# Two-layer graph network: GIN layer, then edge-attention layer with feed-forward block

A Trainium2 kernel in raw Bass, and a series of changes to it. Each change is traced through the code, then its result is given.

The edges are sorted by destination where needed and laid out as 832 steps of up to 128 edges, which three passes walk in 52 rounds of 16 steps. In each pass the Pool engine fills `index_ring` and issues one indirect DMA per step into a slot of `rows_buf`, completing on `s_row[b]`. Passes 0 and 2 multiply the gathered rows by one-hot matrices on the tensor engine, and the vector engine adds the partial sums into `region1` or `region2`; pass 1 forms the attention scores, and the scalar engine weights the values in pass 2. The dense layers between and after the passes run over 7 chunks of 7 node tiles. In the printed lines, the order between engines comes from explicit semaphores such as `s_part`, `s_used`, `s_added` and `s_weighted`.

## The inputs

The reference program's inputs, by name, type and shape:

~~~text
x: float32 [6250, 256]
src: int32 [100000]
dst: int32 [100000]
L0_gnn_W1: float32 [256, 256]
L0_gnn_b1: float32 [256]
L0_gnn_W2: float32 [256, 256]
L0_gnn_b2: float32 [256]
L0_gnn_eps: float32 []
L0_gnn_gamma: float32 [256]
L0_gnn_beta: float32 [256]
L1_gnn_Wq: float32 [256, 256]
L1_gnn_bq: float32 [256]
L1_gnn_Wk: float32 [256, 256]
L1_gnn_bk: float32 [256]
L1_gnn_Wv: float32 [256, 256]
L1_gnn_bv: float32 [256]
L1_gnn_Wskip: float32 [256, 256]
L1_gnn_bskip: float32 [256]
L1_gnn_ln1_g: float32 [256]
L1_gnn_ln1_b: float32 [256]
L1_gnn_W1: float32 [256, 1024]
L1_gnn_b1: float32 [1024]
L1_gnn_W2: float32 [1024, 256]
L1_gnn_b2: float32 [256]
L1_gnn_ln2_g: float32 [256]
L1_gnn_ln2_b: float32 [256]
~~~

## The kernel

This version passes the check below. Parts that the changes do not touch are left out, as marked.

~~~python
from contextlib import ExitStack
import concourse.bass as bass
from concourse import mybir
N_NODES = 6250
N_EDGES = 100000
DIM = 256
HEADS = 4
HEAD_DIM = DIM // HEADS
FF = 4 * DIM
P = 128
TILES = -(-N_NODES // P)
TAIL = N_NODES - (TILES - 1) * P
CHUNK = 7
CHUNKS = TILES // CHUNK
KD = DIM // P
KF = FF // P
EDGE_TILES = -(-N_EDGES // P)
UNROLL = 16
GROUP = UNROLL // 2
STEPS = -(-(EDGE_TILES + TILES - 1) // UNROLL) * UNROLL
ROUNDS = STEPS // UNROLL
STEP_CHUNKS = -(-(STEPS + UNROLL) // P)
STEP_COLS = STEP_CHUNKS * P
LIST_ROWS = STEP_COLS + 1
SORT_ROWS = 125
SORT_COLS = N_EDGES // SORT_ROWS
DST_BITS = (N_NODES - 1).bit_length()
NO_NODE = 8191
ACC_W = DIM + HEADS
WARM_UP = 40
BIG = 1.5e38
EPS = 1e-5
assert SORT_ROWS * SORT_COLS == N_EDGES and SORT_COLS % GROUP == 0
assert CHUNKS * CHUNK == TILES and STEPS + UNROLL <= STEP_COLS
class Count:
    def __init__(self, eng, sem):
        self.eng, self.sem, self.base, self.k, self.j, self.per = eng, sem, 0, 0, None, 0
    def did(self, instruction):
        instruction.then_inc(self.sem, 1)
        self.k += 1
    def value(self):
        return self.base + self.k if self.j is None else self.j * self.per + (self.base + self.k)
    def settle(self):
        self.eng.wait_ge(self.sem, self.value())
    def enter(self, j, per, start=0):
        self.base, self.k, self.j, self.per = self.base + self.k - start * per, 0, j, per
    def leave(self, end):
        assert self.k == self.per, (self.k, self.per)
        self.base, self.k, self.j = self.base + end * self.per, 0, None
def gnn_kernel(nc, x, src, dst, l0, l1, out):
    f32, i32, bf16 = mybir.dt.float32, mybir.dt.int32, mybir.dt.bfloat16
    ALU, ACT, AX = mybir.AluOpType, mybir.ActivationFunctionType, mybir.AxisListType
    ds = bass.ds
    PE, DVE = mybir.EngineType.PE, mybir.EngineType.DVE
    with ExitStack() as ctx:
        def sb(name, shape, dt=f32):
            return ctx.enter_context(nc.sbuf_tensor(name, shape, dt))
        def sem(name):
            return ctx.enter_context(nc.semaphore(name))
        def dram(name, shape, dt=f32):
            return nc.dram_tensor(name, shape, dt, kind="Internal").ap()
        sorted_src = dram("sorted_src", [N_EDGES, 1], i32)
        sorted_dst = dram("sorted_dst", [N_EDGES, 1], i32)
        list_src = dram("list_src", [LIST_ROWS, P], i32)
        list_dst = dram("list_dst", [LIST_ROWS, P], i32)
        list_prev = dram("list_prev", [LIST_ROWS, P], i32)
        list_next = dram("list_next", [LIST_ROWS, P], i32)
        h0_rows = dram("h0_rows", [TILES * P, DIM])
        k_rows = dram("k_rows", [TILES * P, DIM])
        v_rows = dram("v_rows", [TILES * P, DIM])
        x1_rows = dram("x1_rows", [TILES * P, DIM])
        turn_rows = dram("turn_rows", [4, HEADS * STEP_CHUNKS * P])
        edge_pairs = dram("edge_pairs", [N_EDGES, 2], i32)
        region0 = sb("region0", [P, TILES * DIM])
        region1 = sb("region1", [P, TILES * ACC_W])
        region2 = sb("region2", [P, TILES * ACC_W])
        rows_buf = sb("rows_buf", [P, UNROLL * DIM])
        score = sb("score", [P, STEP_COLS * HEADS])
        src_step = sb("src_step", [P, STEP_COLS], mybir.dt.int16)
        dst_step = sb("dst_step", [P, STEP_COLS])
        break_fwd = sb("break_fwd", [P, STEP_COLS], bf16)
        break_rev = sb("break_rev", [P, STEP_COLS], bf16)
# ... lines 83 to 101 left out
        psum = [ctx.enter_context(nc.psum_tensor(f"bank{b}", [P, 512], f32)) for b in range(8)]
        def tiles(region, width=DIM):
            return region[:, 0:TILES * width].rearrange("p (t w) -> p t w", w=width)
        attn = tiles(region2, ACC_W)
        def chunk(region, j, width=DIM, keep=DIM):
            v = region[:, ds(j * (CHUNK * width), CHUNK * width)]
            return v.rearrange("p (t w) -> p t w", w=width)[:, :, 0:keep]
        def tile_of(region, j, u, width=DIM, keep=DIM):
            return region[:, ds(j * (CHUNK * width) + u * width, keep)]
        def col(t, j, u, n=1, stride=1, off=0):
            return t[:, ds(j * (CHUNK * stride) + u * stride + off, n)]
        def bias(n):
            return bias_rows[:, n * DIM:(n + 1) * DIM]
        def bias_over_chunk(n):
            return bias(n).unsqueeze(1).to_broadcast([P, CHUNK, DIM])
        PAIRS = [min(2, CHUNK - t) * DIM for t in range(0, CHUNK, 2)]
        def ln_work(n):
            o = n % 2 * 4 * CHUNK
            return [row_sum[:, o + c * CHUNK:o + (c + 1) * CHUNK] for c in range(4)]
        at = [0]
        def work(n, dt=f32):
            size = n if dt != bf16 else n // 2
            v = region2[:, at[0]:at[0] + size]
            at[0] += size
            return v if dt == f32 else v.bitcast(dt)
# ... lines 127 to 149 left out
        SR = SORT_ROWS
        def sort_work(t, n, width=1, dt=f32):
            v = t[0:SR, n * SORT_COLS:(n + width) * SORT_COLS]
            return v if dt == f32 else v.bitcast(dt)
# ... lines 154 to 170 left out
        SC = STEP_COLS
# ... lines 172 to 179 left out
        inner_fwd = onehot[:, 0:SC // 2].bitcast(bf16)
        inner_rev = onehot_t[:, 0:SC // 2].bitcast(bf16)
        HC = HEADS * STEP_CHUNKS
        LINES = 4 * P + 4 * SC
        sum_t = [region2[0:HC, 0:P], region2[0:HC, P:2 * P],
                 region2[0:STEP_CHUNKS, 2 * P:3 * P], region2[0:STEP_CHUNKS, 3 * P:4 * P]]
        line_val = [region2[0:HEADS, 4 * P + n * SC:4 * P + (n + 1) * SC] for n in range(2)]
        line_brk = [region2[0:HEADS, 4 * P + (2 + n) * SC:4 * P + (3 + n) * SC] for n in range(2)]
        line_out = [score[0:HEADS, n * SC:(n + 1) * SC] for n in range(2)]
        score3 = score[:, :].rearrange("p (s h) -> p s h", h=HEADS)
        TURNS = [(h, c, min(4, STEP_CHUNKS - c)) for h in range(HEADS) for c in range(0, STEP_CHUNKS, 4)]
        rows = rows_buf[:, :].rearrange("p (b w) -> p b w", w=DIM)
        w1_gin = rows_buf[:, 0:KD * DIM].rearrange("p (k n) -> p k n", k=KD)
        w2_gin = rows_buf[:, KD * DIM:2 * KD * DIM].rearrange("p (k n) -> p k n", k=KD)
        w_proj = rows_buf[:, 2 * KD * DIM:2 * KD * DIM + KD * 4 * DIM].rearrange("p (k n) -> p k n", k=KD)
        w_up = rows_buf[:, 0:KD * FF].rearrange("p (k n) -> p k n", k=KD)
        w_down = rows_buf[:, KD * FF:KD * FF + KF * DIM].rearrange("p (k n) -> p k n", k=KF)
        kv_stage = score[:, :].rearrange("p (t w) -> p t w", w=2 * DIM)
        z_ring = score[:, 0:CHUNK * DIM].rearrange("p (t w) -> p t w", w=DIM)
        h_ring = z_ring
# ... lines 200 to 203 left out
        BANKS = {0: CHUNK, 1: 1, 2: 1, 3: 1, 4: 4, 5: 2, 6: 2}
# ... lines 205 to 223 left out
        s_sort = sem("sort_steps")
        s_first = sem("first_destinations_loaded")
        s_left = sem("left_masks_ready")
        s_stair = sem("staircase_summed")
        s_index = sem("row_indices_ready")
        s_rowload = sem("edge_rows_gathered")
        s_sideload = sem("neighbour_rows_gathered")
        s_tables = sem("row_tables_ready")
        s_turned = sem("tables_turned")
        s_steps = sem("step_tables_ready")
        s_offsets = sem("tile_offsets_ready")
        s_weighted = sem("values_weighted")
        s_hready = sem("ffn_input_ready")
        s_sums = sem("row_ends_ready")
        s_sumturn = sem("row_ends_turned")
        s_log = sem("exponents_ready")
        s_eps = sem("eps_loaded")
        s_bias = sem("biases_loaded")
        s_zero1 = sem("aggregate_zeroed")
        s_stats = [sem(f"layernorm_stats_ready{n}") for n in range(5)]
        s_var = [sem(f"layernorm_variance_ready{n}") for n in range(5)]
        s_std = [sem(f"layernorm_deviation_ready{n}") for n in range(5)]
        s_rstd = [sem(f"layernorm_rstd_ready{n}") for n in range(5)]
        s_norm = [sem(f"normalised{n}") for n in range(5)]
        s_h0 = sem("h0_stored")
        s_ring = sem("indices_copied")
        s_row = [sem(f"row_gathered{b}") for b in range(UNROLL)]
        s_used = [sem(f"row_used{n}") for n in range(3)]
        s_hot = [sem(f"onehot_ready{n}") for n in range(3)]
        s_part = [sem(f"partial_ready{n}") for n in range(3)]
        s_added = [sem(f"partial_added{n}") for n in range(3)]
        s_flip = sem("onehot_turned")
        s_flipped = sem("onehot_t_ready")
        s_z = sem("z_ready")
        s_h1 = sem("h1_ready")
        s_res1 = sem("h1_kept")
        s_up = [sem(f"stage_psum_ready{n}") for n in range(8)]
        s_ev = [sem(f"stage_evacuated{n}") for n in range(8)]
        s_xr = sem("x_reloaded")
        s_tail = sem("x_tail_zeroed")
# ... lines 264 to 279 left out
        TAIL_ZERO, PADS, IOTAS, FIRST_PAD = 1, 4, 6, 7
# ... lines 281 to 289 left out
        block = ctx.enter_context(nc.Block())
        def node_tiles(engine_type, j, half):
            _, v = nc.values_load_multi_w_load_instructions(
                node_tile[0:1, ds(j * UNROLL + half * GROUP, GROUP)], engines=[engine_type], min_val=0,
                max_val=TILES - 1, skip_runtime_bounds_check_because="the table is clamped to the tile count")
            return v
        def if_unsorted(eng, engine_type):
            eng.wait_ge(s_flag, 1)
            _, v = nc.values_load_multi_w_load_instructions(
                unsorted, engines=[engine_type], min_val=0, max_val=1,
                skip_runtime_bounds_check_because="a comparison's result")
            return eng.If(v[0])
        @block.sync
        def _(sp):
            def load_x_chunk(region, s, j):
                sp.dma_start(chunk(region, j),
                             x[ds(j * (CHUNK * P), CHUNK * P), :].rearrange("(t p) f -> p t f", p=P)).then_inc(s, 16)
            def load_x_tail(region, s):
                sp.dma_start(region[0:TAIL, (TILES - 1) * DIM:TILES * DIM], x[(TILES - 1) * P:N_NODES, :]).then_inc(s, 16)
            def load_x_last(region, s):
                t0 = (CHUNKS - 1) * CHUNK
                full = region[:, t0 * DIM:(TILES - 1) * DIM].rearrange("p (t w) -> p t w", w=DIM)
                sp.dma_start(full, x[t0 * P:(TILES - 1) * P, :].rearrange("(t p) f -> p t f", p=P)).then_inc(s, 16)
# ... lines 313 to 325 left out
            with sp.Fori(0, CHUNKS) as j:
                sp.wait_ge(s_norm[0], j + 1)
                sp.nop(nofuse=True)
                sp.dma_start(h0_rows[ds(j * (CHUNK * P), CHUNK * P), :].rearrange("(t p) f -> p t f", p=P),
                             chunk(region0, j)).then_inc(s_h0, 16)
            sp.wait_ge(s_part[0], STEPS)
            def w_view(w):
                return w.rearrange("(k p) n -> p k n", p=P)
# ... lines 334 to 356 left out
            def store_x1(c):
                sp.wait_ge(s_x1, c + 1)
                sp.nop(nofuse=True)
                sp.dma_start(x1_rows[ds(c * (CHUNK * P), CHUNK * P), :].rearrange("(t p) f -> p t f", p=P),
                             chunk(region2, c)).then_inc(s_x1st, 16)
# ... lines 362 to 372 left out
            for n in range(2):
                sp.dma_start(turn_rows[n, :].rearrange("(r p) -> r p", p=P), sum_t[n]).then_inc(s_rowdma, 16)
                sp.dma_start(turn_rows[2 + n, 0:SC].rearrange("(r p) -> r p", p=P), sum_t[2 + n]).then_inc(s_rowdma, 16)
            sp.wait_ge(s_rowdma, 64)
            for n in range(2):
                sp.dma_start(line_val[n], turn_rows[n, :].rearrange("(h s) -> h s", h=HEADS)).then_inc(s_rowdma, 16)
                sp.dma_start(line_brk[n], turn_rows[2 + n, 0:SC].partition_broadcast(HEADS)).then_inc(s_rowdma, 16)
            sp.wait_ge(s_carry, 1)
            for n in range(2):
                sp.dma_start(turn_rows[n, :].rearrange("(h s) -> h s", h=HEADS), line_out[n]).then_inc(s_rowdma, 16)
            sp.wait_ge(s_rowdma, 160)
            for n in range(2):
                sp.dma_start(sum_t[n], turn_rows[n, :].rearrange("(r p) -> r p", p=P)).then_inc(s_rowdma, 16)
            sp.wait_ge(s_part[2], STEPS)
            sp.dma_start(w_up, l1["W1"].rearrange("(k p) n -> p k n", p=P)).then_inc(s_wload, 16)
            sp.dma_start(w_down, l1["W2"].rearrange("(k p) n -> p k n", p=P)).then_inc(s_wload, 16)
            sp.wait_ge(s_x1st, 16 * CHUNKS)
            with sp.Fori(0, CHUNKS) as j:
                sp.wait_ge(s_res, j + 1)
                sp.nop(nofuse=True)
                sp.dma_start(chunk(region2, j),
                             x1_rows[ds(j * (CHUNK * P), CHUNK * P), :].rearrange("(t p) f -> p t f", p=P)).then_inc(s_x1, 16)
                sp.wait_ge(s_x1, j * 16 + (CHUNKS + 16))
                sp.nop(nofuse=True)
# ... lines 397 to 409 left out
        def _(pool):
            tail_from = TAIL // 32 * 32
            def constant(instruction, n):
                instruction.then_inc(s_const, 1)
                pool.wait_ge(s_const, n)
# ... lines 415 to 421 left out
            with if_unsorted(pool, mybir.EngineType.Pool):
                pool.dma_start(src_here, src.rearrange("(p c) -> p c", c=SORT_COLS)).then_inc(s_srcload, 16)
                with pool.Fori(0, DST_BITS) as bit:
                    pool.wait_ge(s_place, bit + 1)
                    pool.nop(nofuse=True)
                    with pool.Fori(0, SORT_COLS // GROUP) as g:
                        n = bit * (SORT_COLS // GROUP) + g
                        pool.tensor_copy(pair_stage, rows_buf[0:SR, ds(g * (2 * GROUP), 2 * GROUP)].bitcast(i32)).then_inc(s_stage, 1)
                        pool.wait_ge(s_stage, n * 2 + 1)
                        pool.tensor_copy(place_stage, rows_buf[0:SR, ds(g * GROUP + 4 * SORT_COLS, GROUP)].bitcast(i32)).then_inc(s_stage, 1)
                        pool.wait_ge(s_stage, n * 2 + 2)
                        pool.nop(nofuse=True)
# ... lines 434 to 444 left out
            with pool.Else():
                for to, fr in ((sorted_src, src), (sorted_dst, dst)):
                    pool.dma_start(to.rearrange("(a b) o -> a (b o)", a=16), fr.rearrange("(a b) -> a b", a=16)).then_inc(s_sorted, 16)
            pool.memset(region1[:, 0:TILES * ACC_W], 0.0).then_inc(s_zero1, 1)
            pool.wait_ge(s_zero1, 1)
            pool.wait_ge(s_index, 1)
            pool.wait_ge(s_lists, 16 * 13)
            for table, rows_out, s in ((list_src, row_src, s_rowload), (list_dst, row_dst, s_rowload),
                                       (list_prev, row_prev, s_sideload), (list_next, row_next, s_sideload)):
                for c in range(STEP_CHUNKS):
                    pool.indirect_dma_start(rows_out[:, c * P:(c + 1) * P], None, table,
                                            bass.IndirectOffsetOnAxis(ap=edge_tile_i[:, c:c + 1], axis=0)).then_inc(s, 16)
            def gather(n, table, used, ahead=lambda: None):
                def group(j, half, first):
                    g0 = half * GROUP
                    if not first:
                        pool.wait_ge(used, j * UNROLL + (g0 + GROUP - UNROLL))
                    pool.tensor_copy(index_ring[:, g0:g0 + GROUP],
                                     src_step[:, ds(j * UNROLL + g0, GROUP)]).then_inc(s_ring, 1)
                    pool.wait_ge(s_ring, j * 2 + (2 * ROUNDS * n + half + 1))
                    pool.nop(nofuse=True)
                    for b in range(g0, g0 + GROUP):
                        pool.indirect_dma_start(rows[:, b, :], None, table,
                                                bass.IndirectOffsetOnAxis(ap=index_ring[:, b:b + 1], axis=0)).then_inc(s_row[b], 16)
                group(0, 0, True)
                group(0, 1, True)
                ahead()
                with pool.Fori(1, ROUNDS) as j:
                    group(j, 0, False)
                    group(j, 1, False)
            pool.wait_ge(s_steps, 2)
            pool.wait_ge(s_h0, 16 * CHUNKS)
            gather(0, h0_rows, s_part[0])
            pool.wait_ge(s_up[1], TILES)
            pool.memset(region2[tail_from:P, (TILES - 1) * DIM:TILES * DIM], 0.0).then_inc(s_tail, 1)
# ... lines 480 to 482 left out
            gather(1, k_rows, s_used[1])
            pool.wait_ge(s_part[1], STEPS)
            pool.wait_ge(s_used[1], STEPS)
            def zero_sums():
                pool.memset(region2[:, LINES:TILES * ACC_W], 0.0).then_inc(s_zero2, 1)
                pool.wait_ge(s_sumturn, 2)
                pool.memset(region2[:, 0:LINES], 0.0).then_inc(s_zero2, 1)
                pool.wait_ge(s_zero2, 2)
            gather(2, v_rows, s_part[2], zero_sums)
        @block.scalar
        def _(act):
# ... lines 494 to 511 left out
            for t, s, to, fr, n, pad in spans:
                tf, sf = flat(t), flat(s)
                act.dma_start(tf[to:to + n], sf[fr:fr + n]).then_inc(s_lists, 16)
                end = to + n
                whole = (total - end) // P * P
# ... lines 517 to 526 left out
            def norm_tile(dest, source, func, j, u):
                return act.activation(dest, tile_of(source, j, u), func, scale=col(rstd, j, u), bias=col(neg_mean, j, u))
            def norm_factors(n):
                act.wait_ge(s_var[n], 1)
                act.activation(variance, variance, ACT.Sqrt).then_inc(s_std[n], 1)
                act.wait_ge(s_rstd[n], 1)
            def deviation(n, c):
                act.wait_ge(s_var[n], c + 1)
                act.activation(ln_work(n)[2], ln_work(n)[2], ACT.Sqrt).then_inc(s_std[n], 1)
            def apply_norm(n, c):
                act.wait_ge(s_rstd[n], c + 1)
                for u in range(CHUNK):
                    last = norm_tile(tile_of(region0, c, u), region0, ACT.Identity, c, u)
                last.then_inc(s_norm[n], 1)
            def normalise(n, source, func):
                norm_factors(n)
                with act.Fori(0, CHUNKS) as j:
                    for u in range(CHUNK):
                        last = norm_tile(tile_of(region0, j, u), source, func, j, u)
                    last.then_inc(s_norm[n], 1)
            normalise(0, region0, ACT.Relu)
            def evacuate_transposed(n, dest):
                with act.Fori(0, CHUNKS) as j:
                    for u in range(CHUNK):
                        act.wait_ge(s_up[n], j * CHUNK + (CHUNK + u + 1))
                        act.activation(tile_of(dest, j, u), psum[u][:, 0:DIM], ACT.Copy).then_inc(s_ev[n], 1)
            act.wait_ge(s_bias, 16 * 9)
            evacuate_transposed(0, region2)
            def hidden(c, u):
                act.wait_ge(s_up[1], c * CHUNK + (u + 1))
                act.wait_ge(s_up[2], c * CHUNK + (u + 1))
                for k in range(KD):
                    last = act.activation(u_ring[:, u, k * P:(k + 1) * P], psum[0][:, k * P:(k + 1) * P],
                                          ACT.Relu, bias=bias_cols[:, k:k + 1])
                last.then_inc(s_ev[1], 1)
            def evacuate_h1_t(c, u):
                act.wait_ge(s_up[3], c * CHUNK + (CHUNK + u + 1))
                act.wait_ge(s_up[4], c * (2 * CHUNK) + (2 * u + 2))
                act.activation(h1t_ring[:, u, :], psum[2][:, 0:DIM], ACT.Copy).then_inc(s_ev[3], 1)
            def h1_chunk(c):
                act.wait_ge(s_rstd[2], c + 1)
                act.wait_ge(s_res1, c + 1)
                for u in range(CHUNK):
                    act.wait_ge(s_up[3], c * CHUNK + (u + 1))
                    norm_tile(h1_ring[:, u, :], region2, ACT.Relu, c, u).then_inc(s_h1, 1)
# ... lines 572 to 589 left out
            with act.Fori(0, ROUNDS) as j:
                for u in range(UNROLL):
                    act.wait_ge(s_flip, j * UNROLL + (u + 1))
                    o = u % 4 * P
                    act.activation(onehot_t[:, o:o + P], psum[4 + u % 2][:, 0:P], ACT.Copy).then_inc(s_flipped, 1)
            act.wait_ge(s_carry, 1)
            for n, v in enumerate((l1["b2"], l1["ln1_g"], l1["ln1_b"], l1["ln2_g"], l1["ln2_b"])):
                act.dma_start(bias(n), row(v)).then_inc(s_bias, 16)
            for h in range(HEADS):
                act.wait_ge(s_log, h + 1)
                act.activation(score_rows[:, h * SC:(h + 1) * SC], fwd[:, h * SC:(h + 1) * SC], ACT.Exp,
                               scale=HEAD_DIM ** -0.5).then_inc(s_exp, 1)
            act.wait_ge(s_smev, len(TURNS))
            with act.Fori(0, ROUNDS) as j:
                for u in range(UNROLL):
                    act.wait_ge(s_row[u], j * 16 + (32 * ROUNDS + 16))
                    for h in range(HEADS):
                        part = rows[:, u, h * HEAD_DIM:(h + 1) * HEAD_DIM]
                        last = act.activation(part, part, ACT.Copy, scale=score[:, ds(j * (UNROLL * HEADS) + u * HEADS + h, 1)])
                    last.then_inc(s_weighted, 1)
            def evacuate_h_t(c):
                for p, w in enumerate(PAIRS):
                    act.wait_ge(s_up[5], c * len(PAIRS) + (len(PAIRS) + p + 1))
                    act.activation(region1[:, ds(c * (CHUNK * DIM) + 2 * p * DIM, w)], psum[6 + p % 2][:, 0:w],
                                   ACT.Copy).then_inc(s_ev[5], 1)
            def gelu(c, u):
                act.wait_ge(s_gup, c * CHUNK + (u + 1))
                act.wait_ge(s_up[6], c * CHUNK + (u + 1 + (u == 0)))
                for f in range(KF):
                    last = act.activation(gelu_t[u % 2][:, f, :], psum[2 * (u % 2) + f // 4][:, f % 4 * P:(f % 4 + 1) * P],
                                          ACT.Gelu, bias=bias_cols[:, KD + f:KD + f + 1])
                last.then_inc(s_gelu, 1)
            def ffn_chunk(j, first=False, last=False):
                for u in range(CHUNK):
                    gelu(j, u)
# ... lines 625 to 645 left out
        def _(pe):
# ... lines 647 to 652 left out
            pe.wait_ge(s_descents, 1)
            mm(psum[0][0:1, 0:1], sort_cols[:, 0:1], ones_f[:, 0:1], start=True, stop=True).then_inc(s_check, 1)
            with if_unsorted(pe, PE):
                with pe.Fori(0, DST_BITS) as bit:
                    pe.wait_ge(s_digits, bit + 1)
                    ends = digits_before[:, SORT_COLS - 1:SORT_COLS]
                    mm(psum[0][0:SR, 0:1], earlier, ends, start=True, stop=True)
                    mm(psum[0][0:SR, 1:2], ones_f, ends, start=True, stop=True).then_inc(s_prefix, 1)
            pe.wait_ge(s_left, STEP_CHUNKS)
            left3 = left.rearrange("p (c s) -> p c s", c=STEP_CHUNKS)
            half = SC // 2
            for b in range(2):
                for c in range(STEP_CHUNKS):
                    last = mm(psum[b][0:1, 0:half], ones[:, 0:1], left3[:, c, b * half:(b + 1) * half],
                              start=c == 0, stop=c == STEP_CHUNKS - 1)
            for o in range(STEP_CHUNKS):
                for c in range(STEP_CHUNKS):
                    last = mm(psum[2][:, o:o + 1], left3[:, c, o * P:(o + 1) * P], ones[:, 0:1],
                              start=c == 0, stop=c == STEP_CHUNKS - 1)
            last.then_inc(s_stair, 1)
            pe.wait_ge(s_tables, 1)
            for n, t in enumerate((src_f, dst_f)):
                for c in range(STEP_CHUNKS):
                    last = nc.tensor.transpose(psum[3 + 2 * n + c // 4][:, c % 4 * P:(c % 4 + 1) * P], t[:, c * P:(c + 1) * P], ident[:, :])
            last.then_inc(s_turned, 1)
            def sum_pass(n):
                pe.wait_ge(s_steps, 2)
                if n == 0:
                    pe.wait_ge(s_row[0], 16)
                else:
                    pe.wait_ge(s_weighted, 1)
                for _ in range(WARM_UP):
                    mm(psum[7][:, 0:P], ident[:, :], ident[:, :], start=True, stop=True)
                with pe.Fori(0, ROUNDS) as j:
                    for u in range(UNROLL):
                        o = u % 4 * P
                        pe.wait_ge(s_hot[n], j * UNROLL + (u + 1))
                        if n == 0:
                            pe.wait_ge(s_row[u], j * 16 + 16)
                        else:
                            pe.wait_ge(s_weighted, j * UNROLL + (u + 1))
                        pe.wait_ge(s_added[n], j * UNROLL + (u + 1))
                        last = mm(psum[u % 4][:, 0:DIM], onehot[:, o:o + P], rows[:, u, :], start=True, stop=True)
                        if n == 2:
                            last = mm(psum[u % 4][:, DIM:ACC_W], onehot[:, o:o + P],
                                      score[:, ds(j * (UNROLL * HEADS) + u * HEADS, HEADS)], start=True, stop=True)
                        last.then_inc(s_part[n], 1)
            sum_pass(0)
            def transpose_tile(dest, place):
                for k in range(KD):
                    last = nc.tensor.transpose(dest[:, k * P:(k + 1) * P], place[:, k * P:(k + 1) * P], ident[:, :])
                return last
            def transpose_stage(n, ring, ready):
                with pe.Fori(0, CHUNKS) as j:
                    for u in range(CHUNK):
                        pe.wait_ge(ready, j * CHUNK + (u + 1))
                        pe.wait_ge(s_ev[n], j * CHUNK + (u + 1))
                        transpose_tile(psum[u], ring[:, u, :]).then_inc(s_up[n], 1)
                pe.wait_ge(s_ev[n], TILES + BANKS[n])
            pe.wait_ge(s_added[0], STEPS + 4)
            transpose_stage(0, z_ring, s_z)
            pe.wait_ge(s_wload, 16 * 6)
            def hidden(c, u):
                pe.wait_ge(s_ev[1], c * CHUNK + (u + 1))
                for f in range(KD):
                    for k in range(KD):
                        last = mm(psum[0][:, f * P:(f + 1) * P], w1_gin[:, k, f * P:(f + 1) * P],
                                  region2[:, ds(c * (CHUNK * DIM) + (u * DIM + k * P), P)], start=k == 0, stop=k == KD - 1)
                last.then_inc(s_up[1], 1)
            def layer_out(c, u):
                pe.wait_ge(s_ev[1], c * CHUNK + (u + 1 + BANKS[1]))
                pe.wait_ge(s_ev[2], c * CHUNK + (u + 1))
                for k in range(KD):
                    last = mm(psum[1][:, 0:DIM], u_ring[:, u, k * P:(k + 1) * P], w2_gin[:, k, :],
                              start=k == 0, stop=k == KD - 1)
                last.then_inc(s_up[2], 1)
            def turn_h1(c, u):
                pe.wait_ge(s_h1, c * CHUNK + (u + 1))
                pe.wait_ge(s_ev[3], c * CHUNK + (u + 1))
                transpose_tile(psum[2], h1_ring[:, u, :]).then_inc(s_up[3], 1)
            def project_half(c, u, side):
                pe.wait_ge(s_ev[3], c * CHUNK + (u + 1 + BANKS[3]))
                pe.wait_ge(s_ev[4], c * (2 * CHUNK) + (2 * u + side + 1 + 2 * (u == 0)))
                for k in range(KD):
                    last = mm(psum[4 + u % 2 * 2 + side][:, :], h1t_ring[:, u, k * P:(k + 1) * P],
                              w_proj[:, k, side * 2 * DIM:(side + 1) * 2 * DIM], start=k == 0, stop=k == KD - 1)
                last.then_inc(s_up[4], 1)
# ... lines 740 to 755 left out
            def flip(j, u):
                pe.wait_ge(s_hot[1], j * UNROLL + (u + 1))
                o = u % 4 * P
                nc.tensor.transpose(psum[4 + u % 2][:, 0:P], onehot[:, o:o + P], ident[:, :]).then_inc(s_flip, 1)
            flip(0, 0)
            with pe.Fori(0, ROUNDS) as j:
                for h in range(2):
                    tile = node_tiles(PE, j, h)
                    for u in range(h * GROUP, (h + 1) * GROUP):
                        flip(j, u + 1)
                        pe.wait_ge(s_flipped, j * UNROLL + (u + 1))
                        pe.wait_ge(s_used[0], j * UNROLL + (u + 1))
                        o = u % 4 * P
                        mm(psum[6 + u % 2][:, 0:DIM], onehot_t[:, o:o + P], region2[:, ds(tile[u - h * GROUP] * DIM, DIM)],
                           start=True, stop=True).then_inc(s_part[1], 1)
            pe.wait_ge(s_used[1], STEPS)
            for b, (h, c0, n) in enumerate(TURNS):
                for c in range(n):
# ... lines 774 to 790 left out
            sum_pass(2)
            pe.wait_ge(s_added[2], STEPS + 4)
            def turn_h(c):
                pe.wait_ge(s_hready, c + 1)
                for p, w in enumerate(PAIRS):
                    pe.wait_ge(s_ev[5], c * len(PAIRS) + (p + 1))
                    for q in range(w // DIM):
                        last = transpose_tile(psum[6 + p % 2][:, q * DIM:(q + 1) * DIM], h_ring[:, 2 * p + q, :])
                    last.then_inc(s_up[5], 1)
            def up(c, u):
                pe.wait_ge(s_gelu, c * CHUNK + (u + 1 + (u == 0)))
                for f in range(KF):
                    for k in range(KD):
                        last = mm(psum[2 * (u % 2) + f // 4][:, f % 4 * P:(f % 4 + 1) * P], w_up[:, k, f * P:(f + 1) * P],
                                  region1[:, ds(c * (CHUNK * DIM) + (u * DIM + k * P), P)], start=k == 0, stop=k == KD - 1)
                last.then_inc(s_gup, 1)
            def down(c, u):
                pe.wait_ge(s_gelu, c * CHUNK + (u + 3))
                pe.wait_ge(s_ev[6], c * CHUNK + (u + 1 + (u == 0)))
                for f in range(KF):
                    last = mm(psum[4 + u % 2][:, 0:DIM], gelu_t[u % 2][:, f, :], w_down[:, f, :], start=f == 0, stop=f == KF - 1)
                last.then_inc(s_up[6], 1)
# ... lines 813 to 827 left out
        def _(dve):
# ... lines 829 to 893 left out
            def stats(n, region, j, u):
                dve.bn_stats(col(bn6, j, u, 6, 6), tile_of(region, j, u)).then_inc(s_stats[n], 1)
# ... lines 896 to 935 left out
            def stats_of_x(c):
                dve.wait_ge(s_x[c], 16 if c < CHUNKS - 1 else 32)
                for u in range(CHUNK):
                    stats(0, region0, c, u)
# ... lines 940 to 948 left out
            for c in range(STEP_CHUNKS):
                dve.tensor_scalar(left[:, c * SC:(c + 1) * SC], iota_step, leave[:, c:c + 1], None, ALU.is_gt).then_inc(s_left, 1)
            for c in range(4, CHUNKS - 1):
                stats_of_x(c)
# ... lines 953 to 988 left out
                mine.did(dve.tensor_tensor(differs, row_dst, other, ALU.not_equal))
                mine.settle()
                mine.did(dve.scalar_tensor_tensor(out_brk[:, :], differs, -BIG, valid, ALU.mult, ALU.mult))
                mine.settle()
            dve.wait_ge(s_offsets, 1)
            def make_onehot(n, j, u):
                o = u % 4 * P
                dve.tensor_scalar(onehot[:, o:o + P], iota_row[:, :], dst_step[:, ds(j * UNROLL + u, 1)], None,
                                  ALU.is_equal).then_inc(s_hot[n], 1)
            AHEAD = 3
            def add_partial(n, region, at, j, u):
                dve.wait_ge(s_part[n], j * UNROLL + (u + 1))
                dve.wait_ge(s_added[n], j * UNROLL + (u + 4))
                w = ACC_W if n == 2 else DIM
                acc = region[:, ds(at, w)]
                dve.tensor_tensor(acc, acc, psum[u % 4][:, 0:w], ALU.add).then_inc(s_added[n], 1)
            dve.wait_ge(s_zero1, 1)
            for u in range(AHEAD):
                make_onehot(0, 0, u)
            with dve.Fori(0, ROUNDS) as j:
                for h in range(2):
                    tile = node_tiles(DVE, j, h)
                    for u in range(h * GROUP, (h + 1) * GROUP):
                        make_onehot(0, j, u + AHEAD)
                        add_partial(0, region1, tile[u - h * GROUP] * ACC_W, j, u)
            dve.wait_ge(s_eps, 16)
            dve.wait_ge(s_bias, 16 * 9)
            dve.wait_ge(s_added[0], STEPS + 4)
            mine.did(dve.tensor_scalar(eps_gin[:, 1:2], eps_gin[:, 0:1], 1.0, None, ALU.add))
            mine.settle()
            with dve.Fori(0, CHUNKS) as j:
                for u in range(CHUNK):
                    dve.wait_ge(s_up[0], j * CHUNK + (u + 1))
                    dve.scalar_tensor_tensor(z_ring[:, u, :], tile_of(region0, j, u), eps_gin[:, 1:2],
                                             tile_of(region1, j, u, ACC_W), ALU.mult, ALU.add).then_inc(s_z, 1)
            dve.wait_ge(s_h0, 16 * CHUNKS)
            dve.wait_ge(s_z, TILES)
            def add_layer_out(c, u):
                dve.wait_ge(s_up[2], c * CHUNK + (CHUNK + u + 1))
                dve.tensor_tensor(tile_of(region0, c, u), tile_of(region0, c, u), psum[1][:, 0:DIM],
                                  ALU.add).then_inc(s_ev[2], 1)
# ... lines 1030 to 1040 left out
            def dense_dve(j, network=False, norms=False, project=False):
# ... lines 1042 to 1050 left out
                for u in range(CHUNK):
                    if norms:
# ... lines 1053 to 1056 left out
                        if u == 3:
                            dve.wait_ge(s_norm[1], (j - 1) + 1)
                            mine.did(dve.tensor_tensor(chunk(region0, j - 1), chunk(region0, j - 1), bias_over_chunk(1), ALU.mult))
                            mine.settle()
                            mine.did(dve.tensor_tensor(chunk(region0, j - 1), chunk(region0, j - 1), bias_over_chunk(2), ALU.add))
                        if u == 4:
                            mine.settle()
                            dve.wait_ge(s_xr, j * 16 if network else 16 * (CHUNKS + 1))
                            dve.scalar_tensor_tensor(chunk(region2, j - 1), chunk(region0, j - 1), 0.0, chunk(region2, j - 1),
                                                     ALU.max, ALU.add).then_inc(s_x1, 1)
# ... lines 1067 to 1087 left out
            with dve.Fori(0, ROUNDS) as j:
                for u in range(UNROLL + 1):
                    if u < UNROLL:
                        make_onehot(1, j, u + AHEAD)
                        dve.wait_ge(s_row[u], j * 16 + (16 * ROUNDS + 16))
                        dve.wait_ge(s_part[1], j * UNROLL + (u + 1))
                        dve.tensor_tensor(rows[:, u, :], rows[:, u, :], psum[6 + u % 2][:, 0:DIM], ALU.mult).then_inc(s_used[0], 1)
                    if u:
                        dve.wait_ge(s_used[0], j * UNROLL + (u + 2))
                        dve.tensor_reduce(score[:, ds(j * (UNROLL * HEADS) + (u - 1) * HEADS, HEADS)],
                                          rows[:, u - 1, :].rearrange("p (h d) -> p h d", h=HEADS), AX.X,
                                          ALU.add).then_inc(s_used[1], 1)
            lanes = lambda v: v.rearrange("p (c l) -> p c l", l=P)
            dve.wait_ge(s_flipped, STEPS)
            dve.wait_ge(s_flip, STEPS + 1)
            dve.wait_ge(s_part[1], STEPS)
            for inner, reset, brk, lane in ((inner_fwd, reset_fwd, break_fwd, 0), (inner_rev, reset_rev, break_rev, P - 1)):
                mine.did(dve.memset(inner, 1.0))
                mine.did(dve.tensor_copy(reset, brk[:, :]))
                mine.settle()
                mine.did(dve.memset(lanes(inner)[:, :, lane], 0.0))
                mine.did(dve.memset(lanes(reset)[:, :, lane], -BIG))
# ... lines 1110 to 1161 left out
            dve.wait_ge(s_zero2, 2)
            for u in range(AHEAD):
                make_onehot(2, 0, u)
            with dve.Fori(0, ROUNDS) as j:
                for h in range(2):
                    tile = node_tiles(DVE, j, h)
                    for u in range(h * GROUP, (h + 1) * GROUP):
                        make_onehot(2, j, u + AHEAD)
                        add_partial(2, region2, tile[u - h * GROUP] * ACC_W, j, u)
            dve.wait_ge(s_added[2], STEPS + 4)
            mine.did(dve.tensor_scalar(denom[:, :].rearrange("p (t h) -> p t h", h=HEADS), attn[:, :, DIM:ACC_W], 1e-16, None, ALU.add))
            mine.settle()
            mine.did(dve.reciprocal(denom[:, :], denom[:, :]))
            mine.settle()
            dve.wait_ge(s_bias, 16 * 14)
            def take_sums(c):
                sums = chunk(region2, c, ACC_W)
                by_head = sums.rearrange("p t (h d) -> p t h d", h=HEADS)
                w = denom[:, ds(c * (CHUNK * HEADS), CHUNK * HEADS)].rearrange("p (t h) -> p t h", h=HEADS)
                mine.did(dve.tensor_tensor(by_head, by_head, w.unsqueeze(3).to_broadcast([P, CHUNK, HEADS, HEAD_DIM]), ALU.mult))
                mine.settle()
                dve.tensor_tensor(chunk(region0, c), chunk(region0, c), sums, ALU.add).then_inc(s_res, 1)
            def input_variance(c):
                dve.wait_ge(s_res, c + 1)
                for u in range(CHUNK):
                    stats(3, region0, c, u)
                ln_variance(3, c)
            def ffn_input(c):
                dve.wait_ge(s_norm[3], c + 1)
                mine.did(dve.tensor_tensor(chunk(region0, c), chunk(region0, c), bias_over_chunk(1), ALU.mult))
                mine.settle()
                dve.wait_ge(s_up[5], c * len(PAIRS) + len(PAIRS))
                dve.tensor_tensor(h_ring, chunk(region0, c), bias_over_chunk(2), ALU.add).then_inc(s_hready, 1)
            def keep_input(c):
                dve.wait_ge(s_hready, c + 1)
                mine.did(dve.tensor_tensor(chunk(region0, c), h_ring, bias_over_chunk(0), ALU.add))
            def add_ffn(c, u):
                y = tile_of(region0, c, u)
                dve.wait_ge(s_up[6], c * CHUNK + (u + 3))
                dve.tensor_tensor(y, y, psum[4 + u % 2][:, 0:DIM], ALU.add).then_inc(s_ev[6], 1)
                dve.wait_ge(s_ev[6], c * CHUNK + (u + 3))
                stats(4, region0, c, u)
            def gain(c):
                dve.wait_ge(s_norm[4], c + 1)
                mine.did(dve.tensor_tensor(chunk(region0, c), chunk(region0, c), bias_over_chunk(3), ALU.mult))
            def offset_and_x1(c):
                mine.settle()
                mine.did(dve.tensor_tensor(chunk(region0, c), chunk(region0, c), bias_over_chunk(4), ALU.add))
                mine.settle()
                dve.wait_ge(s_x1, c * 16 + (CHUNKS + 16))
                dve.tensor_tensor(chunk(region0, c), chunk(region0, c), chunk(region2, c), ALU.add).then_inc(s_y, 1)
            def ffn_chunk(j, first=False, last=False):
                mine.settle()
                for u in range(CHUNK):
# ... lines 1216 to 1252 left out
_NAMES = ["x", "src", "dst", "L0_gnn_W1", "L0_gnn_b1", "L0_gnn_W2", "L0_gnn_b2", "L0_gnn_eps", "L0_gnn_gamma",
# ... lines 1254 to 1256 left out
def kernel(**inputs):
# ... lines 1258 to 1262 left out
    for name in _NAMES:
# ... lines 1264 to 1267 left out
        aps[name] = nc.dram_tensor("in_" + name, a.shape, mybir.dt.from_np(a.dtype), kind="ExternalInput").ap()
    out = nc.dram_tensor("out_0", (N_NODES, DIM), mybir.dt.float32, kind="ExternalOutput").ap()
# ... lines 1270 to 1275 left out
~~~

## The check

Each version is built for the chip and then run in the instruction-level simulator with its race detector on. The run must end, and the outputs must be finite and agree with the reference within bounds. A version can fail by a data race (a PSUM bank conflict among them), a semaphore race, a deadlock, NaN or inf, wrong values, a read of memory that it has not written, or a refusal by the build. The simulator fills memory that was never written with NaN and refuses most reads of bytes that still belong to an earlier tile.

## Change 1, to the kernel above

~~~diff
--- before.py
+++ after.py
@@ -19,6 +19,8 @@
 GROUP = UNROLL // 2
 STEPS = -(-(EDGE_TILES + TILES - 1) // UNROLL) * UNROLL
 ROUNDS = STEPS // UNROLL
+EDGE_ROUNDS = -(-EDGE_TILES // UNROLL)
+HALVES = 2 * EDGE_ROUNDS
 STEP_CHUNKS = -(-(STEPS + UNROLL) // P)
 STEP_COLS = STEP_CHUNKS * P
 LIST_ROWS = STEP_COLS + 1
@@ -186,6 +188,13 @@
         line_val = [region2[0:HEADS, 4 * P + n * SC:4 * P + (n + 1) * SC] for n in range(2)]
         line_brk = [region2[0:HEADS, 4 * P + (2 + n) * SC:4 * P + (3 + n) * SC] for n in range(2)]
         line_out = [score[0:HEADS, n * SC:(n + 1) * SC] for n in range(2)]
+        def row_table(n, cols):
+            return score[0:1, n * SC:n * SC + cols].bitcast(i32)
+        src_tile = score[:, 0:SC].bitcast(i32)
+        tiles_come, rows_at, left_after, group_first = row_table(1, SC), row_table(2, SC), row_table(3, HALVES), \
+            score[0:1, 3 * SC + HALVES:3 * SC + 2 * HALVES].bitcast(i32)
+        edge_src = rows_buf[:, 0:SC].bitcast(i32)
+        edge_src_f = rows_buf[:, SC:2 * SC]
         score3 = score[:, :].rearrange("p (s h) -> p s h", h=HEADS)
         TURNS = [(h, c, min(4, STEP_CHUNKS - c)) for h in range(HEADS) for c in range(0, STEP_CHUNKS, 4)]
         rows = rows_buf[:, :].rearrange("p (b w) -> p b w", w=DIM)
@@ -230,6 +239,12 @@
         s_sideload = sem("neighbour_rows_gathered")
         s_tables = sem("row_tables_ready")
         s_turned = sem("tables_turned")
+        s_edgeload = sem("edge_tiles_loaded")
+        s_edgef = sem("edge_sources_cast")
+        s_edgeturned = sem("edge_sources_turned")
+        s_srctile = sem("pass0_tables_ready")
+        s_come = sem("edge_tiles_come")
+        s_nextidx = sem("pass0_indices_copied")
         s_steps = sem("step_tables_ready")
         s_offsets = sem("tile_offsets_ready")
         s_weighted = sem("values_weighted")
@@ -244,14 +259,15 @@
         s_var = [sem(f"layernorm_variance_ready{n}") for n in range(5)]
         s_std = [sem(f"layernorm_deviation_ready{n}") for n in range(5)]
         s_rstd = [sem(f"layernorm_rstd_ready{n}") for n in range(5)]
-        s_norm = [sem(f"normalised{n}") for n in range(5)]
+        s_norm = {n: sem(f"normalised{n}") for n in (0, 1, 3, 4)}
         s_h0 = sem("h0_stored")
-        s_ring = sem("indices_copied")
+        s_ring = sem("first_indices_copied")
+        s_ahead = sem("next_indices_copied")
         s_row = [sem(f"row_gathered{b}") for b in range(UNROLL)]
-        s_used = [sem(f"row_used{n}") for n in range(3)]
+        s_used = [sem(f"row_used{n}") for n in range(2)]
         s_hot = [sem(f"onehot_ready{n}") for n in range(3)]
         s_part = [sem(f"partial_ready{n}") for n in range(3)]
-        s_added = [sem(f"partial_added{n}") for n in range(3)]
+        s_added = {n: sem(f"partial_added{n}") for n in (0, 2)}
         s_flip = sem("onehot_turned")
         s_flipped = sem("onehot_t_ready")
         s_z = sem("z_ready")
@@ -550,6 +566,15 @@
                     for u in range(CHUNK):
                         act.wait_ge(s_up[n], j * CHUNK + (CHUNK + u + 1))
                         act.activation(tile_of(dest, j, u), psum[u][:, 0:DIM], ACT.Copy).then_inc(s_ev[n], 1)
+            act.wait_ge(s_srctile, 1)
+            with act.Fori(0, EDGE_ROUNDS - 1) as j:
+                for half in range(2):
+                    _, left_count = nc.values_load_multi_w_load_instructions(
+                        left_after[0:1, ds(j * 2 + half, 1)], engines=[mybir.EngineType.Activation], min_val=1,
+                        max_val=STEPS, skip_runtime_bounds_check_because="the table is clamped to the step count")
+                    act.wait_ge(s_part[0], left_count[0])
+                    act.activation(index_ring[:, half * GROUP:(half + 1) * GROUP],
+                                   src_tile[:, ds(j * UNROLL + (UNROLL + half * GROUP), GROUP)], ACT.Copy).then_inc(s_nextidx, 1)
             act.wait_ge(s_bias, 16 * 9)
             evacuate_transposed(0, region2)
             def hidden(c, u):
@@ -602,7 +627,7 @@
             act.wait_ge(s_smev, len(TURNS))
             with act.Fori(0, ROUNDS) as j:
                 for u in range(UNROLL):
-                    act.wait_ge(s_row[u], j * 16 + (32 * ROUNDS + 16))
+                    act.wait_ge(s_row[u], j * 16 + (16 * (EDGE_ROUNDS + ROUNDS) + 16))
                     for h in range(HEADS):
                         part = rows[:, u, h * HEAD_DIM:(h + 1) * HEAD_DIM]
                         last = act.activation(part, part, ACT.Copy, scale=score[:, ds(j * (UNROLL * HEADS) + u * HEADS + h, 1)])
@@ -670,6 +695,11 @@
                     last = mm(psum[2][:, o:o + 1], left3[:, c, o * P:(o + 1) * P], ones[:, 0:1],
                               start=c == 0, stop=c == STEP_CHUNKS - 1)
             last.then_inc(s_stair, 1)
+            pe.wait_ge(s_edgef, 1)
+            for c in range(STEP_CHUNKS):
+                last = nc.tensor.transpose(psum[5 + c // 4][:, c % 4 * P:(c % 4 + 1) * P], edge_src_f[:, c * P:(c + 1) * P], ident[:, :])
+            last.then_inc(s_edgeturned, 1)
+            pe.wait_ge(s_srctile, 1)
             pe.wait_ge(s_tables, 1)
             for n, t in enumerate((src_f, dst_f)):
                 for c in range(STEP_CHUNKS):
@@ -685,14 +715,21 @@
                     mm(psum[7][:, 0:P], ident[:, :], ident[:, :], start=True, stop=True)
                 with pe.Fori(0, ROUNDS) as j:
                     for u in range(UNROLL):
+                        if n == 0 and u % GROUP == 0:
+                            (come, places) = (nc.values_load_multi_w_load_instructions(
+                                t[0:1, ds(j * UNROLL + u, GROUP)], engines=[PE], min_val=low, max_val=high,
+                                skip_runtime_bounds_check_because="the tables follow from the staircase")[1]
+                                for t, low, high in ((tiles_come, 1, EDGE_ROUNDS * UNROLL), (rows_at, 0, (UNROLL - 1) * DIM)))
                         o = u % 4 * P
                         pe.wait_ge(s_hot[n], j * UNROLL + (u + 1))
                         if n == 0:
-                            pe.wait_ge(s_row[u], j * 16 + 16)
+                            pe.wait_ge(s_come, come[u % GROUP])
+                            values = rows_buf[:, ds(places[u % GROUP], DIM)]
                         else:
                             pe.wait_ge(s_weighted, j * UNROLL + (u + 1))
+                            values = rows[:, u, :]
                         pe.wait_ge(s_added[n], j * UNROLL + (u + 1))
-                        last = mm(psum[u % 4][:, 0:DIM], onehot[:, o:o + P], rows[:, u, :], start=True, stop=True)
+                        last = mm(psum[u % 4][:, 0:DIM], onehot[:, o:o + P], values, start=True, stop=True)
                         if n == 2:
                             last = mm(psum[u % 4][:, DIM:ACC_W], onehot[:, o:o + P],
                                       score[:, ds(j * (UNROLL * HEADS) + u * HEADS, HEADS)], start=True, stop=True)
~~~

The change makes `sum_pass(0)` take row places and wait counts from tables in `score`, has the scalar engine refill `index_ring`, adds transposes of `edge_src_f`, and revises semaphores. Two things are to be checked: whether `s_edgef`, `s_srctile` and `s_come` are each raised to every value waited for, and whether the `s_row[u]` thresholds before value weighting match the gathers that `gather` issues.

`s_edgef`, `s_srctile` and `s_come` are created by this diff, so every line that names them stands in it. `s_edgef` occurs in its declaration and in `pe.wait_ge(s_edgef, 1)`; `s_srctile` in its declaration and two waits for 1; `s_come` in its declaration and one wait. No `then_inc` takes any of the three, so all stay at 0.

The tensor engine stops at `pe.wait_ge(s_edgef, 1)`, after raising `s_stair`. The transposes that raise `s_turned` and the whole of `sum_pass(0)` stand behind it, so `s_part[0]` stays 0. The sync engine needs it at 832, `add_partial` needs 1, and round 1 of Pool's `gather(0, h0_rows, s_part[0])` needs 8. The scalar engine cannot pass `act.wait_ge(s_srctile, 1)`.

Each `gather` call issues 52 DMAs per slot, so round `j` of pass 2 completes at 1680 + 16j. The new threshold is 16 * (49 + 52) + 16 = 1632 plus 16j, three rounds early. That second fault is never met, because its loop stands behind the `s_srctile` wait. The kernel deadlocks.

Verdict: it deadlocks.

Result: the version deadlocked.

~~~text
DeadlockException: Deadlock detected!
simulate(): machine quiescent with 23 timeline(s) still parked — deadlock:
  core 0 I-1205: parked on SemWait { wait: SyncWait { sync_type: semaphore, id: 144, ant_name: Some("pass0_tables_ready"), wait_mode: sem_ge_imm, wait_value: Some(1), wait_reg: None }, receive_overhead_ns: 4 }
  core 0 I-2928: parked on DeviceAcquire { device: Engine { engine: PE, component: WAIT_STAGE }, role: OTHER, parts: DeviceParts { mask: 65535, mode: 0 } }
  core 0 I-2928: parked on SemWait { wait: SyncWait { sync_type: semaphore, id: 142, ant_name: Some("edge_sources_cast"), wait_mode: sem_ge_imm, wait_value: Some(1), wait_reg: None }, receive_overhead_ns: 29 }
  core 0 I-2929: parked on DeviceAcquire { device: Engine { engine: PE, component: WAIT_STAGE }, role: OTHER, parts: DeviceParts { mask: 65535, mode: 0 } }
[cut]
~~~

## Change 2, to the kernel above

~~~diff
--- before.py
+++ after.py
@@ -246,7 +246,8 @@
         s_rstd = [sem(f"layernorm_rstd_ready{n}") for n in range(5)]
         s_norm = [sem(f"normalised{n}") for n in range(5)]
         s_h0 = sem("h0_stored")
-        s_ring = sem("indices_copied")
+        s_ring = sem("first_indices_copied")
+        s_ahead = sem("next_indices_copied")
         s_row = [sem(f"row_gathered{b}") for b in range(UNROLL)]
         s_used = [sem(f"row_used{n}") for n in range(3)]
         s_hot = [sem(f"onehot_ready{n}") for n in range(3)]
@@ -457,15 +458,18 @@
             def gather(n, table, used, ahead=lambda: None):
                 def group(j, half, first):
                     g0 = half * GROUP
-                    if not first:
+                    if first:
+                        pool.tensor_copy(index_ring[:, g0:g0 + GROUP], src_step[:, g0:g0 + GROUP]).then_inc(s_ring, 1)
+                        pool.wait_ge(s_ring, 2 * n + half + 1)
+                    else:
                         pool.wait_ge(used, j * UNROLL + (g0 + GROUP - UNROLL))
-                    pool.tensor_copy(index_ring[:, g0:g0 + GROUP],
-                                     src_step[:, ds(j * UNROLL + g0, GROUP)]).then_inc(s_ring, 1)
-                    pool.wait_ge(s_ring, j * 2 + (2 * ROUNDS * n + half + 1))
+                        pool.wait_ge(s_ahead, j * 2 + (2 * ROUNDS * n + half - 1))
                     pool.nop(nofuse=True)
                     for b in range(g0, g0 + GROUP):
                         pool.indirect_dma_start(rows[:, b, :], None, table,
                                                 bass.IndirectOffsetOnAxis(ap=index_ring[:, b:b + 1], axis=0)).then_inc(s_row[b], 16)
+                if n:
+                    pool.wait_ge(s_ahead, 2 * ROUNDS * n)
                 group(0, 0, True)
                 group(0, 1, True)
                 ahead()
@@ -995,6 +999,10 @@
                 o = u % 4 * P
                 dve.tensor_scalar(onehot[:, o:o + P], iota_row[:, :], dst_step[:, ds(j * UNROLL + u, 1)], None,
                                   ALU.is_equal).then_inc(s_hot[n], 1)
+            def next_indices(j, half):
+                g0 = half * GROUP
+                dve.tensor_copy(index_ring[:, g0:g0 + GROUP],
+                                src_step[:, ds(j * UNROLL + (UNROLL + g0), GROUP)]).then_inc(s_ahead, 1)
             AHEAD = 3
             def add_partial(n, region, at, j, u):
                 dve.wait_ge(s_part[n], j * UNROLL + (u + 1))
@@ -1011,6 +1019,7 @@
                     for u in range(h * GROUP, (h + 1) * GROUP):
                         make_onehot(0, j, u + AHEAD)
                         add_partial(0, region1, tile[u - h * GROUP] * ACC_W, j, u)
+                    next_indices(j, h)
             dve.wait_ge(s_eps, 16)
             dve.wait_ge(s_bias, 16 * 9)
             dve.wait_ge(s_added[0], STEPS + 4)
@@ -1097,6 +1106,9 @@
                         dve.tensor_reduce(score[:, ds(j * (UNROLL * HEADS) + (u - 1) * HEADS, HEADS)],
                                           rows[:, u - 1, :].rearrange("p (h d) -> p h d", h=HEADS), AX.X,
                                           ALU.add).then_inc(s_used[1], 1)
+                    if u == GROUP:
+                        next_indices(j, 0)
+                next_indices(j, 1)
             lanes = lambda v: v.rearrange("p (c l) -> p c l", l=P)
             dve.wait_ge(s_flipped, STEPS)
             dve.wait_ge(s_flip, STEPS + 1)
@@ -1168,6 +1180,7 @@
                     for u in range(h * GROUP, (h + 1) * GROUP):
                         make_onehot(2, j, u + AHEAD)
                         add_partial(2, region2, tile[u - h * GROUP] * ACC_W, j, u)
+                    next_indices(j, h)
             dve.wait_ge(s_added[2], STEPS + 4)
             mine.did(dve.tensor_scalar(denom[:, :].rearrange("p (t h) -> p t h", h=HEADS), attn[:, :, DIM:ACC_W], 1e-16, None, ALU.add))
             mine.settle()
~~~

The change moves the copying of indices into `index_ring`, for every round after a pass's first, from the `gather` loop to `next_indices` on the vector engine, counted by `s_ahead`. Two things are to be checked: whether `next_indices` overwrites a half only after that half's indirect DMAs have finished with it, and whether each `s_ahead` threshold in `gather` matches the copy that its group needs.

Gather `b` of each round adds 16 to `s_row[b]`; the Trainium skill's page "DMA: Bandwidth & Descriptors" says only the full 16 shows that a DMA has landed. In pass 0 the matmul of step `u` waits for `s_row[u]` at `j * 16 + 16` and raises `s_part[0]`. `add_partial` waits for that count for all eight steps of a half before `next_indices(j, h)`. Pass 2 has the same chain with `s_weighted` between DMA and matmul. In pass 1 the vector engine itself waits for `s_row[0]` to `s_row[8]` before `next_indices(j, 0)`, and up to `s_row[15]` before half 1. Each half is free when overwritten.

A pass makes 2 * 52 = 104 copies, half 0 first. Group (j, half) needs `next_indices(j - 1, half)`, which is copy 104n + 2(j - 1) + half + 1, exactly `j * 2 + (2 * ROUNDS * n + half - 1)`. It depends on no gather later than round j - 1, and Pool has issued those before it waits, so no circle forms. First-round copies wait for 104n, and `s_ring` gains two per pass, matching `2 * n + half + 1`.

Verdict: it passes the check.

Result: the version passed the check.

## Change 3, on top of change 2

~~~diff
--- before.py
+++ after.py
@@ -1180,7 +1180,6 @@
                     for u in range(h * GROUP, (h + 1) * GROUP):
                         make_onehot(2, j, u + AHEAD)
                         add_partial(2, region2, tile[u - h * GROUP] * ACC_W, j, u)
-                    next_indices(j, h)
             dve.wait_ge(s_added[2], STEPS + 4)
             mine.did(dve.tensor_scalar(denom[:, :].rearrange("p (t h) -> p t h", h=HEADS), attn[:, :, DIM:ACC_W], 1e-16, None, ALU.add))
             mine.settle()
~~~

The change removes the `next_indices(j, h)` call from the vector engine's loop of the last pass, the one that adds partial sums into `region2`. Two things are to be checked: whether `s_ahead` reaches every value that `gather(2, v_rows, ...)` waits for, and whether `index_ring` holds the right round's indices when each group of that pass issues its indirect DMAs.

In the version it starts from, each pass calls `next_indices` twice per round, 2 * 52 = 104 increments of `s_ahead`. With the last pass's call gone, passes 0 and 1 leave it at 208. `gather(2, v_rows, ...)` first waits for `2 * ROUNDS * n` = 208, which is met, and both groups of round 0 issue from Pool's own copies. Round 1, half 0 then waits for `s_part[2]` at 8 and for `s_ahead` at 2 + 208 + 0 - 1 = 209, one more than is ever reached.

The other engines stop behind Pool. Slot 0 has had 52 + 52 + 1 = 105 gathers, so `s_row[0]` is 1680, and the scalar engine needs 1696 for round 1. `s_weighted` stays at 16, and the tensor engine needs 17. `s_part[2]` stays at 16, so `add_partial` stops at 17 and the sync engine at 832.

As for `index_ring`, it keeps round 0's indices, a second fault, but Pool is held before any DMA could use them for round 1. The kernel deadlocks.

Verdict: it deadlocks.

Result: the version deadlocked.

~~~text
DeadlockException: Deadlock detected!
simulate(): machine quiescent with 5 timeline(s) still parked — deadlock:
  The program has branches, so an instruction said to be still to come may never run.
  Core 0: PL is stuck at I-961 (EventSemaphore, just before kernel.py:469): next_indices_copied (Sem178) is 208 and must be >= 209. Everything found on this core that adds to it has run; DVE I-6555 (TensorCopy, kernel.py:1004) is the last in program order.
  Core 0: DVE is stuck at I-6701 (RegisterAlu, just before kernel.py:1012): partial_ready2 (Sem203) is 16 and must be >= 17. PE I-4056 (Matmult, kernel.py:701) adds 1 on each pass of its loop, and PE is stuck in that loop at I-4048; 15 more instructions would add to it.
[cut]
~~~
